# A change to a kernel

A Trainium2 kernel in raw Bass. Each change is traced through the code before it is run; then its result is given, and at the end why.

## The inputs

From the reference program:

~~~python
kernel_name = 'mk_adaln_d2_jaxref_r8_a43de1'
~~~

The reference program's inputs, by name, type and shape:

~~~text
L0_attn_x: float32 [8, 256, 256]
L0_attn_w_qkv: float32 [256, 6144]
L0_attn_w_out: float32 [2048, 256]
L0_ffn_lut: float32 [16]
L0_ffn_gate_idx: int32 [688, 256]
L0_ffn_up_idx: int32 [688, 256]
L0_ffn_down_idx: int32 [256, 688]
L0_c: float32 [8, 256]
L0_wmod: float32 [256, 1536]
L1_attn_Wqkv: float32 [256, 768]
L1_attn_Wproj: float32 [256, 256]
L1_attn_lambda_q1: float32 [8]
L1_attn_lambda_k1: float32 [8]
L1_attn_lambda_q2: float32 [8]
L1_attn_lambda_k2: float32 [8]
L1_ffn_gate_w: float32 [8, 256]
L1_ffn_w1: float32 [8, 352, 256]
L1_ffn_w2: float32 [8, 256, 176]
L1_c: float32 [8, 256]
L1_wmod: float32 [256, 1536]
~~~

## The kernel

This version passes the check below. Parts that the changes do not touch are left out, as marked.

~~~python
from contextlib import ExitStack
import concourse.bass as bass
from concourse import mybir
F32 = mybir.dt.float32
F32R = mybir.dt.float32r
I32 = mybir.dt.int32
ALU = mybir.AluOpType
ACT = mybir.ActivationFunctionType
AX = mybir.AxisListType.X
P = 128
B, T, C = 8, 256, 256
CC = C // P
TT = T // P
H0, D0 = 16, 128
SCALE0 = D0 ** -0.5
LUT, INTER = 16, 688
FK = -(-INTER // P)
FP = FK * P
H1, D1 = 16, 8
SCALE1 = D1 ** -0.5
# ... lines 21 to 23 left out
EI = E1 * I1
EK = EI // P
NARROW_AT = {0: (1, 0), 2: (1, 1), 4: (2, 0), 6: (2, 1), 8: (3, 0), 10: (3, 1)}
DIFF_AT = 7
PREP_AT = 10
STEPS = 4 * B
OFF = 8
PIECE = 1024
RING = 3
NEG = -(2.0 ** 100)
FLAT_B = 2 * CC * FP + FK * C
PART = -(-FLAT_B // (B - 1) // 4) * 4
NB = -(-FLAT_B // PIECE)
NGU = -(-2 * CC * EI // PIECE)
def repeat(ap, axis, n):
    ap = ap.unsqueeze(axis)
    shape = list(ap.shape)
    shape[axis] = n
    return ap.broadcast_to(shape)
def last_user(k, slots, chunks):
    return k - slots if k >= slots else max(j for j in range(chunks) if j % slots == k % slots) - chunks
def program(nc, x_in, c_t0, c_t1, wmod0, wmod1, wqkv0, wout0, lut_b, ffn_idx, w_c, w_vp, lam_v, gatew, w_gu, w_d, out,
            phases=4):
    ctx = ExitStack()
    with ctx:
# ... lines 49 to 51 left out
        def sem(name, events=1, head=0):
            made = ctx.enter_context(nc.semaphore(name))
            per[name], ahead[name] = events, head
            names[id(made)] = name
            return made
        def at(s, step, n=0):
            name = names[id(s)]
            return step * per[name] + (n + 1 + ahead[name])
        names = {}
        bank = [ctx.enter_context(nc.psum_tensor(f"bank{i}", [P, 512], F32)) for i in range(8)]
        tr_ps, y_ps = bank[6], bank[7]
# ... lines 63 to 66 left out
        raw = sb("raw", [P, RING, PIECE])
# ... lines 68 to 83 left out
        work = sb("work", [P, 2048])
# ... lines 85 to 108 left out
        euler = sb("euler", [P, TT, E1])
        r_l = sb("r_l", [P, TT, E1])
        r_e = sb("r_e", [P, TT, E1])
# ... lines 112 to 114 left out
        W = sb("W", [P, 32768], F32R)
# ... lines 116 to 118 left out
        pt = sb("pt", [P, 2, 2, TT, T], F32R)
# ... lines 120 to 127 left out
        WB = W[:, 0:2 * FLAT_B].rearrange("p (l n) -> p l n", l=2)
# ... lines 129 to 132 left out
        WC = W[:, C0:C0 + 8192].rearrange("p (l m c n) -> p l m c n", l=2, m=4, c=CC)
        WVP = W[:, C0 + 8192:C0 + 10240].rearrange("p (l n) -> p l n", l=2)
# ... lines 135 to 137 left out
        WGU = W[:, G0:G0 + 4 * CC * EI].rearrange("p (l n) -> p l n", l=2)
        WG1 = WGU[:, :, 0:CC * EI].rearrange("p l (c n) -> p l c n", c=CC)
        WU1 = WGU[:, :, CC * EI:2 * CC * EI].rearrange("p l (c n) -> p l c n", c=CC)
        WDD = W[:, 0:2 * EK * C].rearrange("p (l n) -> p l n", l=2)
        WD1 = WDD.rearrange("p l (k n) -> p l k n", k=EK)
        sel = W[0:E1, G0 + 4 * CC * EI:G0 + 4 * CC * EI + EI]
        gur = pt
        def gu_slot(k, part):
            return pt[:, k % 2, part, k // 2 % 2, :]
        sg = work[:, 0:512].rearrange("p (s n) -> p s n", s=2)
        guf = work[:, 512:1024].rearrange("p (s n) -> p s n", s=2)
        def gated(k):
            return work[:, (512, 768, 1536, 1792)[k % 4]:][:, 0:T]
        pc = work[:, 0:1536].rearrange("p (s m n) -> p s m n", s=2, m=2)
        v1 = work[:, 1536:2048].rearrange("p (t n) -> p t n", t=TT)
        ptf = raw[:, 2, 0:768].rearrange("p (s n) -> p s n", s=2)
# ... lines 154 to 160 stand in the diff
        comb_r = qk[0:E1, 0, :, 0, :]
        s_const = sem("s_const")
        s_pool = sem("s_pool")
        raw_in = [sem(f"raw_in{i}") for i in range(RING)]
# ... lines 165 to 209 left out
        def slot(n):
            return raw[:, n % RING, :].rearrange("p (c n) -> p c n", c=4 if pieces[n][0] == "o" else CC)
        flat = raw[:, :, :].rearrange("p s n -> p (s n)")
        idx = flat[:, 0:PART].bitcast(I32)
# ... lines 214 to 219 stand in the diff
                return WO[:, part, 4 * g:4 * (g + 1), :]
            if kind == "v":
                return WV[:, part, :, 512 * g:512 * (g + 1)]
            return WQK[:, part, :, "qk".index(kind), 512 * g:512 * (g + 1)]
        qk_full, qk_hi, qk_lo = sem("qk_full", H0), sem("qk_hi", H0), sem("qk_lo", H0, OFF)
        s_full, s_max, s_exp = sem("s_full", H0), sem("s_max", H0), sem("s_exp", H0, OFF)
        s_rden, s_norm = sem("s_rden", H0), sem("s_norm", H0)
        pt_full, pt_hi, pt_lo = sem("pt_full", H0), sem("pt_hi", H0), sem("pt_lo", H0, OFF)
        o_full, o_hi, o_lo = sem("o_full", H0), sem("o_hi", H0), sem("o_lo", H0, OFF)
# ... lines 229 to 235 stand in the diff
        entry = sem("entry", LUT, OFF)
        pchain = sem("pchain", LUT - 1, OFF)
        pchain2 = sem("pchain2")
        dec_out_1 = sem("dec_out_1")
        bc_hi = sem("bc_hi")
        wc_ok, wd_ok, lam_ok, lam_exp, lane_ok = (sem(n) for n in ("wc_ok", "wd_ok", "lam_ok", "lam_exp", "lane_ok"))
        gu_full, gu_silu, gu_mul = sem("gu_full", FK), sem("gu_silu", FK), sem("gu_mul", FK, OFF)
        gu_hi, gu_lo, down_done = sem("gu_hi", FK), sem("gu_lo", FK, OFF), sem("down_done", FK, OFF)
        eg_full, eg_silu, eg_up, eg_mul = (
            sem("eg_full", EK), sem("eg_silu", EK), sem("eg_up", EK, OFF), sem("eg_mul", EK, OFF))
        eg_hi, eg_lo, edown = sem("eg_hi", EK), sem("eg_lo", EK, OFF), sem("edown", EK, OFF)
# ... lines 247 to 252 stand in the diff
        e_full, e_max, e_exp, e_diff = sem("e_full", H1), sem("e_max", H1), sem("e_exp", H1, OFF), sem("e_diff", H1)
        e_rec, e_rat = sem("e_rec", H1), sem("e_rat", H1)
        t_full, t_ok, av_done = sem("t_full", H1), sem("t_ok", H1, OFF), sem("av_done", H1, OFF)
# ... lines 256 to 258 left out
        def narrow_ps(g, m):
            return tr_ps if (g, m) == (0, 1) else bank[0]
        @block.sync
        def _(sp):
            sp.sem_inc(x_store, 16)
            sp.sem_inc(x_load, 16)
            x9 = x_in.rearrange("(s t p) c -> s p t c", t=TT, p=P)
            sp.dma_start(x_cur[:, :, :], x9[0]).then_inc(x_first, 16)
            for n, (kind, g) in enumerate(pieces):
# ... lines 268 to 273 left out
                sp.dma_start(slot(n), piece(kind, g)).then_inc(raw_in[n % RING], 16)
# ... lines 275 to 277 left out
            for first, last in ((0, min(3, phases) * B), (3 * B, phases * B)):
# ... lines 279 to 281 left out
                with sp.Fori(first, last) as s:
                    sp.wait_ge(x_moved, at(x_moved, s))
                    sp.sem_inc(sp_carrier, 1)
                    dst = x_steps[s + B] if first == 0 else out_steps[s - 3 * B]
                    sp.dma_start(dst, x_out[:, :, :]).then_inc(x_store, 16)
                    sp.dma_start(x_next[:, :, :], x_steps[s + 2]).then_inc(x_load, 16)
                    sp.wait_ge(x_store, at(x_store, s, 15))
                    sp.sem_inc(sp_carrier, 1)
# ... lines 290 to 294 left out
        def _(pool):
# ... lines 296 to 303 left out
            pool.sem_inc(pchain, OFF)
            def rstd_stage(s):
                pool.wait_ge(var_ok, at(var_ok, s))
                nc.gpsimd.tensor_tensor(rstd[:, :], ve[:, :], mhalf[:, 0:TT], ALU.pow).then_inc(rstd_ok, 1)
# ... lines 308 to 323 left out
            pool.sem_inc(dec_out_1, 1)
            ffn_parts = ffn_idx.rearrange("p (b n) -> b p n", b=B)
            pool.dma_start(idx, ffn_parts[0]).then_inc(idx_in, 16)
            with pool.Fori(1, B) as b:
                for j in range(1, LUT):
                    pool.wait_ge(entry, at(entry, b - 1, j))
                    if j > 1:
                        pool.sem_inc(p_carrier, 1)
# ... lines 332 to 334 left out
                pool.sem_inc(p_carrier, 1)
                pool.dma_start(ffn_w.rearrange("p (b n) -> b p n", b=B - 1)[b - 1], decoded).then_inc(dec_out, 16)
                pool.dma_start(idx, ffn_parts[b]).then_inc(idx_in, 16)
                pool.wait_ge(dec_out, b * 16)
# ... lines 339 to 402 stand in the diff
                        pool.dma_start(x_early, x_steps[2 * B + b + 1]).then_inc(early_in, 16)
                    if b:
                        pool.wait_ge(d_read, at(d_read, b - 1))
                        nc.gpsimd.tensor_tensor(square[:, :, :], y_t[:, :, :], y_t[:, :, :], ALU.mult
                                                ).then_inc(d_square, 1)
                        pool.wait_ge(rms_in, at(rms_in, b - 1))
                        nc.gpsimd.tensor_tensor(ssum[:, :], ssum[:, :], mhalf[:, :], ALU.pow).then_inc(rms_ok, 1)
                        pool.wait_ge(rms_ok, at(rms_ok, b - 1))
# ... lines 411 to 439 stand in the diff
                    pool.sem_inc(p_carrier, 1)
                    pool.wait_ge(x_store, at(x_store, 2 * B + b + 1, 15))
                    pool.sem_inc(p_carrier, 1)
                    pool.dma_start(x_early, x_steps[3 * B + b + 1]).then_inc(early_in, 16)
                    rstd_stage(b + 3 * B + 1)
                    router(b + 1)
        @block.scalar
        def _(act):
            act.sem_inc(s_exp, OFF)
            act.sem_inc(e_exp, OFF)
            act.sem_inc(t_ok, OFF)
            act.sem_inc(v1_ok, OFF)
            act.sem_inc(y_ev, OFF)
# ... lines 453 to 456 left out
            def split(x):
                n = pieces.index(x)
                act.wait_ge(raw_in[n % RING], 16 * (n // RING + 1))
                act.activation(wa(x, 0), slot(n), ACT.Copy, scale=SCALE0 if x[0] == "q" else 1.0).then_inc(raw_hi, 1)
# ... lines 461 to 467 left out
            def finish(s, y_ps=y_ps, ready=None):
                if ready:
                    done, batch, last_one = ready
                    act.wait_ge(done, at(done, batch, last_one))
# ... lines 472 to 484 left out
            def head_step(b, i, cur=True, prev=True):
                if cur:
                    act.wait_ge(qk_full, at(qk_full, b, i))
                    nc.scalar.activation(qk[:, i % 2, 0].rearrange("p m n -> p (m n)"), bank[i % 2][:, :], ACT.Copy
                                         ).then_inc(qk_hi, 1)
                if cur and i == H0 - 1:
                    prep(b + 1)
                n = i - 3
                if n >= 0 and cur or n < 0 and prev:
                    act.wait_ge(o_full, at(o_full, b, n))
                    act.wait_ge(proj_done, at(proj_done, b, n - 4))
                    nc.scalar.activation(ot[:, n % 4, 0, :], bank[4][:, 0:T], ACT.Copy).then_inc(o_hi, 1)
                n = i - 1
                if n >= 0 and cur or n < 0 and prev:
                    act.wait_ge(s_max, at(s_max, b, n))
                    for t in range(TT):
                        last = nc.scalar.activation(probs[:, n % 2, t, :], bank[2][:, t * T:(t + 1) * T], ACT.Exp,
                                                    bias=nmax[:, n % 2, t:t + 1], accum_out=den[:, n % 2, t:t + 1])
                    last.then_inc(s_exp, 1)
                if cur and i % 2 == 0:
                    act.wait_ge(v_full, at(v_full, b, i // 2))
                    nc.scalar.activation(v[:, i // 4 % 2, 0, i // 2 % 2, :], bank[5][:, :], ACT.Copy).then_inc(v_hi, 1)
                n = i - 2
                if n >= 0 and cur or n < 0 and prev:
                    act.wait_ge(pt_full, at(pt_full, b, n))
                    nc.scalar.activation(pt[:, n % 2, 0].rearrange("p t n -> p (t n)"), bank[3][:, :], ACT.Copy
                                         ).then_inc(pt_hi, 1)
                if i == 3 and prev:
                    finish(b - 1, ready=(proj_done, b - 1, H0 - 1))
            nc.scalar.activation(warm[:, :], mhalf[:, 0:1], ACT.Exp)
            for i in range(H0):
                head_step(0, i, prev=False)
                for x in late_pieces.get(i, []):
                    if x not in mods:
                        split(x)
# ... lines 520 to 532 stand in the diff
                    if k == 4 and cur:
                        prep(b + B + 1, bank[4])
# ... lines 535 to 539 left out
                    if n >= 0 and cur or n < 0 and prev:
                        act.wait_ge(gu_mul, at(gu_mul, b, n))
                        act.wait_ge(down_done, at(down_done, b, last_user(n % FK, 4, FK) - (n < 0) * FK))
                        nc.scalar.activation(gu_slot(n % FK, 0), guf[:, n % 2, :], ACT.Copy).then_inc(gu_hi, 1)
# ... lines 544 to 550 left out
            if phases > 2:
# ... lines 552 to 556 left out
                def head_step(b, i, cur=True, prev=True, following=True):
                    n = i - 2
                    if n >= 0 and cur or n < 0 and prev:
                        act.wait_ge(t_full, at(t_full, b, n))
                        act.wait_ge(av_done, at(av_done, b, n - 2))
                        nc.scalar.activation(ptf[:, n % 2, :], bank[4][:, 0:384], ACT.Copy).then_inc(t_ok, 1)
                    if i == 2 and cur:
                        act.wait_ge(v1_full, at(v1_full, b))
                        act.wait_ge(av_done, at(av_done, b - 1, H1 - 1))
                        nc.scalar.activation(v1[:, :, :].rearrange("p t n -> p (t n)"), tr_ps[:, :], ACT.Copy
                                             ).then_inc(v1_ok, 1)
                    if cur and i in NARROW_AT:
                        narrow(b, *NARROW_AT[i])
                    if i == 15 and following:
                        narrow(b + 1, 0, 1)
                    if i == PREP_AT + 2 and cur:
                        prep(b + 2 * B + 1)
                    if cur:
                        act.wait_ge(e_max, at(e_max, b, i))
                        for t in range(TT):
                            keys = (t + 1) * P
                            ps = bank[(1, 3)[i % 2] if t else (2, 5)[i % 2]]
                            for m in range(2):
                                last = nc.scalar.activation(pc[:, i % 2, m, t * P:t * P + keys],
                                                            ps[:, m * keys:(m + 1) * keys], ACT.Exp,
                                                            bias=nmax1[:, i % 2, t, m:m + 1],
                                                            accum_out=den1[:, i % 2, t, m:m + 1])
                        last.then_inc(e_exp, 1)
                    if i == DIFF_AT + 2 and prev:
                        finish(b + 2 * B - 1, tr_ps)
                    if i == 13 and following:
# ... lines 588 to 594 stand in the diff
                for i in range(H1):
                    head_step(0, i, prev=False)
                with act.Fori(1, B - 1) as b:
                    for i in range(H1):
# ... lines 599 to 606 stand in the diff
                        act.wait_ge(cbt_full, at(cbt_full, b))
                        act.wait_ge(bc_full, at(bc_full, b - 1, EK - 1))
                        nc.scalar.activation(comb_r[:, 0], bank[3][0:E1, 0:T], ACT.Copy).then_inc(cb_hi, 1)
                    if k == 3 and prev:
                        finish(b + 3 * B - 1, ready=(edown, b - 1, EK - 1))
# ... lines 612 to 617 left out
                    n = k - 2
                    if n >= 0 and cur or n < 0 and prev:
# ... lines 620 to 626 stand in the diff
                        chunk(b, k)
                for k in range(4):
                    chunk(B, k, cur=False)
        @block.vector
        def _(dve):
            seq = [0]
            def link(ins):
                seq[0] += 1
                ins.then_inc(dchain, 1)
                dve.wait_ge(dchain, seq[0])
            for s_ in (qk_lo, pt_lo, o_lo, v_lo, x_moved, d_read, entry, gu_lo, eg_lo, gu_mul, eg_mul, eg_up, c_ok, cb_lo):
                dve.sem_inc(s_, OFF)
            link(nc.vector.memset(mod[:, STEPS:, :], 0.0))
            def table(l):
                dve.wait_ge(mod_ps, 3 * (l + 1))
                part = mod[:, 2 * B * l:2 * B * (l + 1), :]
                src = (bank[0], tr_ps)[l][:, 0:96].rearrange("p (u k b) -> p u b k", u=2, k=6)
# ... lines 644 to 731 left out
            def head_step(b, i, cur=True, prev=True):
# ... lines 733 to 777 left out
                if n >= 0 and cur or n < 0 and prev:
                    dve.wait_ge(pt_hi, at(pt_hi, b, n))
                    nc.vector.tensor_tensor(pt[:, n % 2, 1].rearrange("p t n -> p (t n)"), bank[3][:, :],
                                            pt[:, n % 2, 0].rearrange("p t n -> p (t n)").bitcast(F32),
                                            ALU.subtract).then_inc(pt_lo, 1)
# ... lines 783 to 791 left out
            for i in range(H0):
                head_step(0, i, prev=False)
# ... lines 794 to 798 left out
            with dve.Fori(1, B) as b:
                for i in range(H0):
# ... lines 801 to 812 stand in the diff
                    if cur:
                        dve.wait_ge(gu_lo, at(gu_lo, b, k - 2))
                        dve.wait_ge(gu_silu, at(gu_silu, b, k))
                        nc.vector.tensor_tensor(guf[:, k % 2, :], sg[:, k % 2, :], bank[k % 4][:, T:2 * T], ALU.mult
                                                ).then_inc(gu_mul, 1)
                    n = k - 1
                    if n >= 0 and cur or n < 0 and prev:
                        dve.wait_ge(gu_hi, at(gu_hi, b, n))
                        nc.vector.tensor_tensor(gu_slot(n % FK, 1), guf[:, n % 2, :],
                                                gu_slot(n % FK, 0).bitcast(F32), ALU.subtract).then_inc(gu_lo, 1)
# ... lines 823 to 826 left out
                    if k == 1 and cur:
                        dve.wait_ge(early_in, at(early_in, b, 15))
                        dve.sem_inc(carrier, 1)
# ... lines 830 to 839 left out
            if phases > 2:
# ... lines 841 to 848 left out
                def output(b, stage):
                    if stage == 0:
                        dve.wait_ge(av_done, at(av_done, b, H1 - 1))
                        r1 = repeat(rall_old[:, :, :].rearrange("p h t -> p t h"), 3, 16)
                        nc.vector.tensor_tensor(y_t[:, :, :].rearrange("p t (h d) -> p t h d", h=H1),
                                                y_ps[:, :].rearrange("p (t h d) -> p t h d", t=TT, h=H1),
                                                r1, ALU.mult).then_inc(d_read, 1)
                    else:
# ... lines 857 to 860 left out
                        dve.sem_inc(carrier, 1)
# ... lines 862 to 864 left out
                def head_step(b, i, cur=True, prev=True, following=True):
                    if cur:
# ... lines 867 to 871 left out
                                                           ps[:, 0:2 * keys].rearrange("p (m n) -> p m n", m=2),
                                                           AX, ALU.max, negate=True)
# ... lines 874 to 881 stand in the diff
                    if i == 14 and following:
                        narrow(b + 1, 0, 0)
# ... lines 884 to 887 left out
                    if n >= 0 and cur or n < 0 and prev:
                        dve.wait_ge(e_exp, at(e_exp, b, n))
                        nc.vector.reciprocal(rall[:, n % H1, :, :], den1[:, n % 2, :, :]).then_inc(e_rec, 1)
                        dve.wait_ge(e_rec, at(e_rec, b, n))
                        nc.vector.scalar_tensor_tensor(out=ratio[:, n % 2, :], in0=den1[:, n % 2, :, 0],
                                                       scalar=nlam[:, 0:1], in1=rall[:, n % H1, :, 1], op0=ALU.mult,
                                                       op1=ALU.mult).then_inc(e_rat, 1)
                        dve.wait_ge(e_rat, at(e_rat, b, n))
                        for t in range(TT):
                            lo, hi = t * P, t * P + (t + 1) * P
# ... lines 898 to 908 left out
                    if i == PREP_AT - 1 and cur:
                        dve.wait_ge(early_in, at(early_in, b + B, 15))
                        dve.sem_inc(carrier, 1)
# ... lines 912 to 916 left out
                    if i == 15 and following:
# ... lines 918 to 920 left out
                for i in range(H1):
                    head_step(0, i, prev=False)
                with dve.Fori(1, B - 1) as b:
                    for i in range(H1):
# ... lines 925 to 934 stand in the diff
                                            ALU.max).then_inc(lg_max, 1)
                    dve.wait_ge(lg_max, at(lg_max, b))
                    nc.vector.tensor_tensor(r_l[:, :, :], bank[3][:, 0:TT * E1].rearrange("p (t e) -> p t e", t=TT),
                                            repeat(r_max[:, :], 2, E1), ALU.subtract).then_inc(lg_sub, 1)
                def router_weights(b):
                    dve.wait_ge(lg_exp, at(lg_exp, b))
# ... lines 941 to 961 left out
                def chunk(b, k, cur=True, prev=True):
# ... lines 963 to 968 left out
                    if cur:
                        dve.wait_ge(eg_silu, at(eg_silu, b, k))
                        dve.wait_ge(eg_lo, at(eg_lo, b, last_user(k, 4, EK)))
# ... lines 972 to 974 left out
                    if n >= 0 and cur or n < 0 and prev:
                        dve.wait_ge(bc_full, at(bc_full, b, n))
                        dve.sem_inc(carrier, 1)
# ... lines 978 to 981 left out
                    if n >= 0 and cur or n < 0 and prev:
                        dve.wait_ge(eg_hi, at(eg_hi, b, n))
                        nc.vector.tensor_tensor(gu_slot(n % EK, 1), gated(n % EK),
                                                gu_slot(n % EK, 0).bitcast(F32), ALU.subtract).then_inc(eg_lo, 1)
# ... lines 986 to 989 left out
                    if k == 3 and cur:
                        dve.wait_ge(early_in, at(early_in, b + 2 * B, 15))
                        dve.sem_inc(carrier, 1)
# ... lines 993 to 995 left out
                    if k == 7 and cur:
# ... lines 997 to 1005 stand in the diff
                        chunk(b, k)
# ... lines 1007 to 1009 left out
        def _(pe):
            for s_ in (proj_done, av_done, down_done, edown, bc_full):
                pe.sem_inc(s_, OFF)
            pe.wait_ge(c_silu, 1)
            def modulation(x):
                n = pieces.index(x)
                l, ps = int(x[0]), (bank[0], tr_ps)[int(x[0])]
                pe.wait_ge(raw_in[n % RING], 16 * (n // RING + 1))
# ... lines 1018 to 1053 left out
            def head_step(b, i, cur=True, prev=True):
# ... lines 1055 to 1126 left out
            if phases > 1:
                pe.wait_ge(raw2_used, NB)
# ... lines 1129 to 1159 left out
                    for k in range(FK):
                        chunk(b, k)
# ... lines 1162 to 1168 stand in the diff
                    if x == 0:
                        pe.wait_ge(c_ok, at(c_ok, b, 2 * g + m - 1 - ((g, m) in ((0, 1), (1, 0)))))
                    last = three(narrow_ps(g, m)[:, x * T:(x + 1) * T],
                                 lambda j, a: WC[:, a, 2 * m + x, j, g * P:(g + 1) * P],
# ... lines 1173 to 1180 left out
                def head_step(b, i, cur=True, prev=True, following=True):
                    if cur:
                        g, lo = i // 4, 32 * (i % 4)
                        if i % 4 == 0:
                            pe.wait_ge(c_ok, at(c_ok, b, 2 * g + 1))
                        pe.wait_ge(e_exp, at(e_exp, b, i - 2))
# ... lines 1187 to 1249 left out
                    if i == DIFF_AT + 1 and prev:
                        pe.wait_ge(dr_lo, at(dr_lo, b - 1))
                        for c in range(CC):
                            last = three(tr_ps[:, c * T:(c + 1) * T], lambda j, a: WP1[:, a, j, c * P:(c + 1) * P],
                                         lambda j, a: dr[:, a, j, :], CC)
                        last.then_inc(y_full, 1)
                    if i == DIFF_AT + 3 and prev:
# ... lines 1257 to 1259 left out
                for i in range(H1):
                    head_step(0, i, prev=False)
                with pe.Fori(1, B - 1) as b:
                    for i in range(H1):
# ... lines 1264 to 1271 stand in the diff
                    pe.wait_ge(h_hi, at(h_hi, b + 3 * B))
                    pe.wait_ge(cb_lo, at(cb_lo, b - 1))
                    for t in range(TT):
                        for c in range(CC):
                            last = nc.tensor.matmul(bank[3][:, t * E1:(t + 1) * E1], h_f[:, c, t * P:(t + 1) * P],
                                                    gw_sb[:, c, :], start=(c == 0), stop=(c == CC - 1))
                    last.then_inc(lg_full, 1)
                def weights_transposed(b):
                    pe.wait_ge(cb_ok, at(cb_ok, b))
                    for t in range(TT):
                        last = nc.tensor.transpose(bank[3][:, t * P:(t + 1) * P], comb[:, t, :], ident[:, :])
                    last.then_inc(cbt_full, 1)
                def spread(b, k):
                    k %= EK
                    pe.wait_ge(eg_mul, at(eg_mul, b, last_user(k, 2, EK)))
# ... lines 1287 to 1299 left out
                def chunk(b, k, cur=True, prev=True):
                    if cur:
                        if k == 0:
                            pe.wait_ge(h_ok, at(h_ok, b + 3 * B))
                        pe.wait_ge(eg_up, at(eg_up, b, last_user(k, 3, EK)))
# ... lines 1305 to 1320 left out
                        prep(b + 3 * B + 1, xn_early)
                    if k == 6 and cur:
# ... lines 1323 to 1332 stand in the diff
                for k in range(5):
                    chunk(B, k, cur=False)
# ... lines 1335 to 1369 left out
~~~

## The check

Each version is built for the chip and then run in the instruction-level simulator with its race detector on. The run must end, and the outputs must be finite and agree with the reference within bounds. A version can fail by a data race, a semaphore race, a deadlock, NaN or inf, wrong values, a read of memory that it has not written, or a refusal by the build. The simulator fills memory that was never written with NaN and refuses most reads of bytes that still belong to an earlier tile.

## Change 1, to the kernel above

~~~diff
--- before.py
+++ after.py
@@ -154,7 +154,7 @@
         x_early = spare[:, 0:512].rearrange("p (t n) -> p t n", t=TT)
         xn_early = spare[:, 512:1024].rearrange("p (t n) -> p t n", t=TT)
         square = spare[:, 1024:1536].rearrange("p (t n) -> p t n", t=TT)
-        dr = pt[:, 0]
+        dr = v[:, 0, :, :, T:2 * T]
         comb = work[:, 1024:1280].rearrange("p (t n) -> p t n", t=TT)
         r_gt = work[:, 1280:1408].rearrange("p (t e j) -> p t e j", t=TT, e=E1)
         r_eq = work[:, 1408:1536].rearrange("p (t e j) -> p t e j", t=TT, e=E1)
@@ -214,6 +214,8 @@
         decoded = flat[:, PART:2 * PART]
         def entries(j):
             return decoded if j == 0 else flat[:, (2 + j % 2) * PART:(3 + j % 2) * PART]
+        def raw_b(n):
+            return work[:, 1024:2048] if n == 3 else raw[:, n % 4, :]
         def wa(x, part):
             kind, g = x
             if kind == "o":
@@ -229,7 +231,7 @@
         v_full, v_hi, v_lo = sem("v_full", 8), sem("v_hi", 8), sem("v_lo", 8, OFF)
         proj_done = sem("proj_done", H0, OFF)
         ffn_w = nc.dram_tensor("ffn_w", (P, (B - 1) * PART), F32).ap()
-        raw2_in = [sem(f"raw2_in{i}") for i in range(RING)]
+        raw2_in = [sem(f"raw2_in{i}") for i in range(NB)]
         raw2_used = sem("raw2_used")
         small_in = sem("small_in")
         idx_in, dec_out = sem("idx_in"), sem("dec_out")
@@ -247,6 +249,7 @@
         bc_full = sem("bc_full", EK, OFF)
         lg_full, lg_max, lg_sub, lg_exp, cb_ok, cbt_full, cb_hi, cb_lo = (
             sem("lg_full"), sem("lg_max"), sem("lg_sub"), sem("lg_exp"), sem("cb_ok"), sem("cbt_full"), sem("cb_hi"), sem("cb_lo", 1, OFF))
+        comb_clear = sem("comb_clear")
         dr_chain, r_rec = sem("dr_chain", 6), sem("r_rec")
         v1_full, v1_ok = sem("v1_full"), sem("v1_ok", 1, OFF)
         c_full, c_hi, c_ok = sem("c_full", 8), sem("c_hi", 8), sem("c_ok", 8, OFF)
@@ -339,64 +342,62 @@
                 pool.sem_inc(dec_out_1, 1)
                 rstd_stage(b + 1)
             if phases > 1:
-                def load2(n, src, width):
-                    pool.dma_start(raw[:, n % RING, 0:width], src).then_inc(raw2_in[n % RING], 16)
                 pool.wait_ge(idx_in, 16 * B)
                 for n in range(NB):
-                    if n >= RING:
-                        pool.wait_ge(raw2_used, n - RING + 1)
-                    load2(n, ffn_w[:, n * PIECE:min((n + 1) * PIECE, FLAT_B)], min(PIECE, FLAT_B - n * PIECE))
-                chain = [0]
+                    lo, width = n * PIECE, min(PIECE, FLAT_B - n * PIECE)
+                    if n == 4:
+                        pool.wait_ge(raw2_used, 1)
+                    pool.dma_start(raw_b(n)[:, 0:width], ffn_w[:, lo:lo + width]).then_inc(raw2_in[n], 16)
+                count = {"chain": 0, "load": B}
                 def link(ins):
-                    chain[0] += 1
+                    count["chain"] += 1
                     ins.then_inc(pchain2, 1)
-                    pool.wait_ge(pchain2, chain[0])
-                def split_flat(n, dst, lo, width, done):
-                    link(nc.gpsimd.tensor_copy(dst[:, 0, lo:lo + width], raw[:, n % RING, 0:width]))
-                    link(nc.gpsimd.tensor_tensor(dst[:, 1, lo:lo + width], raw[:, n % RING, 0:width],
+                    pool.wait_ge(pchain2, count["chain"])
+                def load(place, src):
+                    pool.dma_start(place, src).then_inc(idx_in, 16)
+                    count["load"] += 1
+                    pool.wait_ge(idx_in, 16 * count["load"])
+                def load_split(place, src, dst, lo, width, done):
+                    place = place[:, 0:width]
+                    load(place, src)
+                    link(nc.gpsimd.tensor_copy(dst[:, 0, lo:lo + width], place))
+                    link(nc.gpsimd.tensor_tensor(dst[:, 1, lo:lo + width], place,
                                                  dst[:, 0, lo:lo + width].bitcast(F32), ALU.subtract))
                     pool.sem_inc(done, 1)
-                pool.wait_ge(raw2_used, NB)
-                pool.wait_ge(proj_done, at(proj_done, B - 1, H0 - 1))
-                load2(NB, w_c, 1024)
-                load2(NB + 1, w_vp, 1024)
-                later = [(w_gu, n * PIECE, min(PIECE, 2 * CC * EI - n * PIECE)) for n in range(NGU)]
+                def split_c(m):
+                    for c in range(CC):
+                        src = repeat(q[:, m, c].rearrange("p (h d) -> p h d", d=D1), 2, 4)
+                        hi = WC[:, 0, m, c].rearrange("p (h r d) -> p h r d", r=4, d=D1)
+                        lo = WC[:, 1, m, c].rearrange("p (h r d) -> p h r d", r=4, d=D1)
+                        link(nc.gpsimd.tensor_copy(hi, src))
+                        link(nc.gpsimd.tensor_tensor(lo, src, hi.bitcast(F32), ALU.subtract))
+                    pool.sem_inc(wc_ok, 1)
+                pool.wait_ge(raw2_used, 3)
+                q = raw[:, 2, :].rearrange("p (m c n) -> p m c n", m=4, c=CC)
+                load(raw[:, 2, :], w_c)
+                pool.wait_ge(qk_full, at(qk_full, B - 1, H0 - 1))
+                for m in (0, 2):
+                    link(nc.gpsimd.tensor_scalar(q[:, m], q[:, m], SCALE1, None, ALU.mult))
+                split_c(0)
                 for b in range(B):
                     pool.wait_ge(xn_ok, at(xn_ok, B + b))
+                    if b == 0:
+                        pool.wait_ge(proj_done, at(proj_done, B - 1, H0 - 1))
                     pool.wait_ge(x_store, at(x_store, b + 1, 15))
                     pool.dma_start(x_early, x_steps[B + b + 1]).then_inc(early_in, 16)
                     rstd_stage(B + b + 1)
-                    if b == 0:
-                        n = NB
-                        pool.wait_ge(raw2_in[n % RING], 16 * (n // RING + 1))
-                        q = raw[:, n % RING, :].rearrange("p (m c n) -> p m c n", m=4, c=CC)
-                        for m in (0, 2):
-                            link(nc.gpsimd.tensor_scalar(q[:, m], q[:, m], SCALE1, None, ALU.mult))
-                    if b in (0, 1):
-                        for m in (2 * b, 2 * b + 1):
-                            for c in range(CC):
-                                src = repeat(q[:, m, c].rearrange("p (h d) -> p h d", d=D1), 2, 4)
-                                hi = WC[:, 0, m, c].rearrange("p (h r d) -> p h r d", r=4, d=D1)
-                                lo = WC[:, 1, m, c].rearrange("p (h r d) -> p h r d", r=4, d=D1)
-                                link(nc.gpsimd.tensor_copy(hi, src))
-                                link(nc.gpsimd.tensor_tensor(lo, src, hi.bitcast(F32), ALU.subtract))
-                        pool.sem_inc(wc_ok, 1)
-                    if b == 2:
-                        n = NB + 1
-                        load2(NB + 2, *[w_gu[:, 0:PIECE], PIECE])
-                        pool.wait_ge(raw2_in[n % RING], 16 * (n // RING + 1))
-                        split_flat(n, WVP, 0, 1024, wc_ok)
-                    if b >= 2:
-                        k = b - 2
-                        n = NB + 2 + k
-                        if k + 1 < NGU:
-                            load2(n + 1, w_gu[:, (k + 1) * PIECE:min((k + 2) * PIECE, 2 * CC * EI)],
-                                  min(PIECE, 2 * CC * EI - (k + 1) * PIECE))
-                        pool.wait_ge(raw2_in[n % RING], 16 * (n // RING + 1))
-                        split_flat(n, WGU, k * PIECE, later[k][2], wd_ok)
+                    if b < 3:
+                        split_c(b + 1)
+                    if b == 3:
+                        load_split(raw[:, 0], w_vp, WVP, 0, PIECE, wc_ok)
             if phases > 2:
                 pool.wait_ge(down_done, at(down_done, B - 1, FK - 1))
+                def router(b):
+                    pool.wait_ge(lg_sub, at(lg_sub, b))
+                    nc.gpsimd.tensor_tensor(r_e[:, :, :], euler[:, :, :], r_l[:, :, :], ALU.pow).then_inc(lg_exp, 1)
                 for b in range(B + 1):
+                    if b == B:
+                        router(0)
                     if b < B:
                         pool.wait_ge(xn_ok, at(xn_ok, 2 * B + b))
                         pool.wait_ge(x_store, at(x_store, B + b + 1, 15))
@@ -411,29 +412,24 @@
                         yv = y_t[:, :, :].rearrange("p t (h d) -> p t h d", h=H1)
                         rr = repeat(ssum[:, :].rearrange("p (t h) -> p t h", t=TT), 3, 16)
                         nc.gpsimd.tensor_tensor(yv, yv, rr, ALU.mult).then_inc(d_ok, 1)
-                    if b == 0:
+                    if b < B:
+                        rstd_stage(2 * B + b + 1)
+                    if b < NGU // 2:
+                        for k in (2 * b, 2 * b + 1):
+                            lo, width = k * PIECE, min(PIECE, 2 * CC * EI - k * PIECE)
+                            load_split(raw[:, k % 2], w_gu[:, lo:lo + width], WGU, lo, width, wd_ok)
+                    if b == NGU // 2:
                         link(nc.gpsimd.memset(flat[0:E1, 0:EI], 1.0))
                         for cmp, base, sign in ((ALU.is_ge, 0, 1), (ALU.is_ge, I1 - 1, -1)):
                             link(nc.gpsimd.affine_select(out=flat[0:E1, 0:EI], in_=flat[0:E1, 0:EI], compare_op=cmp,
                                                          fill=0.0, base=base, pattern=[[sign, EI]],
                                                          channel_multiplier=-sign * I1))
                         link(nc.gpsimd.tensor_copy(sel, flat[0:E1, 0:EI]))
-                    if 1 <= b <= 3:
-                        lo = (b - 1) * PIECE
-                        width = min(PIECE, EK * C - lo)
-                        pool.dma_start(raw[:, b % 2, 0:width], w_d[:, lo:lo + width]).then_inc(idx_in, 16)
-                        pool.wait_ge(idx_in, 16 * (B + b))
-                        link(nc.gpsimd.tensor_copy(WDD[:, 0, lo:lo + width], raw[:, b % 2, 0:width]))
-                        link(nc.gpsimd.tensor_tensor(WDD[:, 1, lo:lo + width], raw[:, b % 2, 0:width],
-                                                     WDD[:, 0, lo:lo + width].bitcast(F32), ALU.subtract))
-                        pool.sem_inc(wd_ok, 1)
-                    if b < B:
-                        rstd_stage(2 * B + b + 1)
+                    if NGU // 2 < b <= NGU // 2 + 3:
+                        k = b - NGU // 2 - 1
+                        lo, width = k * PIECE, min(PIECE, EK * C - k * PIECE)
+                        load_split(raw[:, k % 2], w_d[:, lo:lo + width], WDD, lo, width, wd_ok)
             if phases > 3:
-                def router(b):
-                    pool.wait_ge(lg_sub, at(lg_sub, b))
-                    nc.gpsimd.tensor_tensor(r_e[:, :, :], euler[:, :, :], r_l[:, :, :], ALU.pow).then_inc(lg_exp, 1)
-                router(0)
                 pool.wait_ge(x_copy, 32)
                 with pool.Fori(0, B) as b:
                     pool.wait_ge(xn_ok, at(xn_ok, 3 * B + b))
@@ -520,13 +516,14 @@
             with act.Fori(1, B) as b:
                 for i in range(H0):
                     head_step(b, i)
-            for i in range(4):
-                head_step(B, i, cur=False)
+            for i in range(5):
+                if i < 4:
+                    head_step(B, i, cur=False)
+                if phases > 1:
+                    lo, width = i * PIECE, min(PIECE, FLAT_B - i * PIECE)
+                    act.wait_ge(raw2_in[i], 16)
+                    nc.scalar.activation(WB[:, 0, lo:lo + width], raw_b(i)[:, 0:width], ACT.Copy).then_inc(bc_hi, 1)
             if phases > 1:
-                for n in range(NB):
-                    lo, width = n * PIECE, min(PIECE, FLAT_B - n * PIECE)
-                    act.wait_ge(raw2_in[n % RING], 16 * (n // RING + 1))
-                    nc.scalar.activation(WB[:, 0, lo:lo + width], raw[:, n % RING, 0:width], ACT.Copy).then_inc(bc_hi, 1)
                 def chunk(b, k, cur=True, prev=True):
                     if k == 2 and prev:
                         finish(b + B - 1, ready=(down_done, b - 1, FK - 1))
@@ -588,7 +585,7 @@
                         narrow(b + 1, 0, 0)
                     if i == DIFF_AT and prev:
                         act.wait_ge(dt_full, at(dt_full, b - 1))
-                        nc.scalar.activation(dr[:, 0].rearrange("p c n -> p (c n)"), tr_ps[:, :], ACT.Copy
+                        nc.scalar.activation(dr[:, 0], tr_ps[:, :].rearrange("p (c n) -> p c n", c=CC), ACT.Copy
                                              ).then_inc(dr_hi, 1)
                 narrow(0, 0, 0)
                 narrow(0, 0, 1)
@@ -599,8 +596,6 @@
                         head_step(b, i)
                 for i in range(H1):
                     head_step(B - 1, i, following=False)
-                for i in range(DIFF_AT + 4):
-                    head_step(B, i, cur=False, following=False)
             if phases > 3:
                 def chunk(b, k, cur=True, prev=True):
                     if k == 1 and cur:
@@ -620,7 +615,13 @@
                         act.wait_ge(eg_mul, at(eg_mul, b, n))
                         act.wait_ge(edown, at(edown, b, last_user(n % EK, 4, EK) - (n < 0) * EK))
                         nc.scalar.activation(gu_slot(n % EK, 0), gated(n % EK), ACT.Copy).then_inc(eg_hi, 1)
+                def tail(*steps):
+                    for i in steps:
+                        head_step(B, i, cur=False, following=False)
+                tail(0, 1, 2)
                 for k in range(EK):
+                    if k == 3:
+                        tail(*range(3, DIFF_AT + 3))
                     chunk(0, k, prev=False)
                 with act.Fori(1, B) as b:
                     for k in range(EK):
@@ -801,12 +802,12 @@
                     head_step(b, i)
             for i in range(6):
                 head_step(B, i, cur=False)
+                if phases > 1 and i < NB:
+                    lo, width = i * PIECE, min(PIECE, FLAT_B - i * PIECE)
+                    dve.wait_ge(bc_hi, i + 1)
+                    nc.vector.tensor_tensor(WB[:, 1, lo:lo + width], raw_b(i)[:, 0:width],
+                                            WB[:, 0, lo:lo + width].bitcast(F32), ALU.subtract).then_inc(raw2_used, 1)
             if phases > 1:
-                for n in range(NB):
-                    lo, width = n * PIECE, min(PIECE, FLAT_B - n * PIECE)
-                    dve.wait_ge(bc_hi, n + 1)
-                    nc.vector.tensor_tensor(WB[:, 1, lo:lo + width], raw[:, n % RING, 0:width],
-                                            WB[:, 0, lo:lo + width].bitcast(F32), ALU.subtract).then_inc(raw2_used, 1)
                 def chunk(b, k, cur=True, prev=True):
                     if k == FK - 1 and cur:
                         prep_low(b + B + 1, free=(gu_full, b, FK - 1))
@@ -874,8 +875,8 @@
                         last.then_inc(e_max, 1)
                     if i == DIFF_AT + 1 and prev:
                         dve.wait_ge(dr_hi, at(dr_hi, b - 1))
-                        nc.vector.tensor_tensor(dr[:, 1].rearrange("p c n -> p (c n)"), tr_ps[:, :],
-                                                dr[:, 0].rearrange("p c n -> p (c n)").bitcast(F32), ALU.subtract
+                        nc.vector.tensor_tensor(dr[:, 1], tr_ps[:, :].rearrange("p (c n) -> p c n", c=CC),
+                                                dr[:, 0].bitcast(F32), ALU.subtract
                                                 ).then_inc(dr_lo, 1)
                     if i == DIFF_AT + 4 and prev:
                         finish(b + 2 * B - 1, late=True)
@@ -925,10 +926,7 @@
                         head_step(b, i)
                 for i in range(H1):
                     head_step(B - 1, i, following=False)
-                for i in range(DIFF_AT + 5):
-                    head_step(B, i, cur=False, following=False)
             if phases > 3:
-                link(nc.vector.memset(comb[:, :, :], 0.0))
                 def router_logits(b):
                     dve.wait_ge(lg_full, at(lg_full, b))
                     nc.vector.tensor_reduce(r_max[:, :], bank[3][:, 0:TT * E1].rearrange("p (t e) -> p t e", t=TT), AX,
@@ -997,9 +995,19 @@
                         router_logits(b + 1)
                     if k == 9 and cur:
                         router_weights(b + 1)
+                def tail(*steps):
+                    for i in steps:
+                        head_step(B, i, cur=False, following=False)
+                tail(0, 1)
                 router_logits(0)
+                tail(2)
+                nc.vector.memset(comb[:, :, :], 0.0).then_inc(comb_clear, 1)
+                dve.wait_ge(comb_clear, 1)
                 router_weights(0)
+                tail(3, 4)
                 for k in range(EK):
+                    if k == 3:
+                        tail(*range(5, DIFF_AT + 5))
                     chunk(0, k, prev=False)
                 with dve.Fori(1, B) as b:
                     for k in range(EK):
@@ -1162,7 +1170,7 @@
                 for k in range(4):
                     chunk(B, k, cur=False)
             if phases > 2:
-                pe.wait_ge(wc_ok, 3)
+                pe.wait_ge(wc_ok, 5)
                 def narrow(b, g, m, x):
                     if g == 0:
                         pe.wait_ge(h_ok, at(h_ok, b + 2 * B))
@@ -1264,8 +1272,6 @@
                         head_step(b, i)
                 for i in range(H1):
                     head_step(B - 1, i, following=False)
-                for i in range(DIFF_AT + 4):
-                    head_step(B, i, cur=False, following=False)
             if phases > 3:
                 pe.wait_ge(wd_ok, NGU + 3)
                 def router(b):
@@ -1323,10 +1329,19 @@
                         router(b + 1)
                     if k == EK - 1 and cur:
                         weights_transposed(b + 1)
+                def tail(*steps):
+                    for i in steps:
+                        head_step(B, i, cur=False, following=False)
+                tail(0, 1)
+                pe.wait_ge(e_exp, at(e_exp, B - 1, H1 - 1))
                 router(0)
-                weights_transposed(0)
+                tail(2)
                 for k in range(EK):
+                    if k == 3:
+                        tail(*range(3, DIFF_AT + 4))
                     chunk(0, k, prev=False)
+                    if k == 0:
+                        weights_transposed(0)
                 with pe.Fori(1, B) as b:
                     for k in range(EK):
                         chunk(b, k)
~~~

### Trace

1. Hunks in order.
- `dr` moves from `pt[:, 0]` to `v[:, 0, :, :, T:2 * T]`.
- `raw_b` places FFN piece 3 in `work[:, 1024:2048]` and the others in `raw` slots 0, 1, 2, 0.
- `raw2_in` becomes NB semaphores, and `comb_clear` is new.
- Pool: new FFN loads, `split_c(0)` before the `proj_done` wait, w_vp at b=3; w_gu, `sel` and w_d move into the layer-1 loop; `router(0)` moves to b=8.
- ACT and DVE: the WB split interleaves with the layer-0 tail, and `dr` operands are reshaped.
- ACT, DVE, PE: layer-1 tails interleave with chunks 0 to 2 of the expert phase. PE waits `wc_ok` 5.

2. Constants. FK=6, FP=768, FLAT_B=3072+1536=4608, NB=5 (last width 512), PART=660. The old `later[k][2]` with k up to 5 and three w_d pieces give NGU=6 and EK of 11 or 12, so EI is 1408 or 1536.

3. FFN loads. Piece 0, 1, 2 go to raw slots, 3 to work, and 4 to raw slot 0 after `pool.wait_ge(raw2_used, 1)`. That increment is DVE's, after its read of piece 0, which itself follows `bc_hi` 1, ACT's read. Each `raw2_in[n]` receives one DMA of 16, so no wait can be met by another DMA. Decode used flat 0 to 2640; `dec_out` and `idx_in` 128 are waited before the loads. Whether layer 0 uses `work[:, 1024:2048]` is in lines left out. The printed FFN users, `sg` 0:512 and `guf` 512:1024, do not meet it.

4. Does the interleaved WB split deadlock? ACT step i, then piece i; DVE step i, then `bc_hi` i+1. DVE piece i therefore needs ACT step i finished.
- ACT step 0 needs `s_max` of head 15 and DVE step 0 precedes its piece 0. Step 1 needs `pt_full` of 15.
- ACT step 2 needs `o_full` of 15, hence `pt_lo` of 15. DVE would have to make it by step 2. A lag above 3 would, in the steady loop, put it behind a next-step `qk_hi` wait if that wait stands first; the exact DVE lag is in lines left out.
- ACT step 3 waits `proj_done` of 15, hence `o_lo` of 15. A lag of 4 puts it in DVE step 3, behind only piece 2, which ACT has issued.
The printed lines show no cycle.

5. WB and WC against layer-0 weights. ACT now writes `WB` before `proj_done` of 15. It has already waited `qk_full(b, 15)` and the last `v_full` in program order, so QK and V weights there are free; output weights there would not be. Pool waits `qk_full` of 15 before `split_c(0)`, then `proj_done` before the remaining groups. The W layout is in lines left out, and nothing printed puts WO under WB or WC's m=0 blocks.

6. `idx_in` count. One load before the Fori and seven inside make 8, so `count["load"]` starts at B correctly. Every later `load` waits for its own 16 before the next, so no two DMAs share a wait in flight. w_c into raw slot 2 follows `raw2_used` 3: piece 2 is read by both engines. w_vp into slot 0 at b=3 needs piece 4 read, thus `raw2_used` 5; Pool waits only 3 there. It has also waited `xn_ok(B + 3)`, a value prepared within FFN chunk loops, and PE enters those only after `pe.wait_ge(raw2_used, NB)`. The chain orders it.

7. `wc_ok`: `split_c` 0 to 3 gives 4, w_vp the fifth; PE waits 5. `ptf` occupies raw slot 2, which holds `q`. ACT writes `ptf` only after `t_full`, after PE passed `wc_ok` 5, after the last split. Closed.

8. Layer-1 Pool loop. b=0,1,2 load k=0..5 in slots 0 and 1; b=3 builds `sel` in flat 0:EI, below 2048, clear of `ptf`; b=4,5,6 load w_d. `wd_ok` reaches 6+3=9, PE's value. At b=6 Pool needs only `d_read` of 5, so PE's wait before its tail is reachable. WDD overwrites WB after `down_done` of the last FFN chunk.

9. `dr` operands. `v[:, 0, :, :, 256:512]` has [P, part, 2, 256]; ACT and DVE now use [P, 2, 256] on both sides, and PE reads `dr[:, a, j, :]` as [P, 256]. DVE has one PSUM input, as the Trainium skill requires for VectorE. The move frees `pt`, which `gu_slot` writes during expert chunks 0 to 2. Other layer-1 uses of `v` are in lines left out.

10. Does `router(0)` overwrite bank 3 under the last scores? Head 15 uses bank 3 for t=1. `pe.wait_ge(e_exp, at(e_exp, B - 1, H1 - 1))` orders ACT's exp read, and `e_exp` follows `e_max`, DVE's read. `h_hi(24)` comes from `prep(b + 2 * B + 1)` with b=7.

11. `comb` is work 1024:1280, inside `pc` slot 1 (768:1536), which head 15 used. The memset follows `router_logits(0)`, hence `lg_full`. ACT's `t_full` lag is 2, so PE transposes head 15 by tail step 1, before router(0). The Trainium skill states that matmuls complete in program order, so `lg_full` covers the transpose. DVE's own differences precede that transpose, which reads them, so `lg_full` covers them too. `comb_clear` orders the memset before `router_weights`.

12. Other work reuse. `sg` (0:512) and `gated` 0, 1, 2 (512, 768, 1536) overwrite pc and v1. ACT writes `sg` after `eg_full` from PE chunk 0, which stands after PE tail(2). PE's tail step 2 fits av of head 15, ACT having given `t_ok` at its step 1. `gated` follows `eg_silu`. The first expert down product into `y_ps` needs `eg_hi` (lag 2) and `eg_lo`, so chunk 3 or later; PE's steps 3 to 10, with `dr_lo` behind `d_read`, stand before chunk 3.

13. Deadlock across the three tails.
- DVE `router_weights` waits `lg_exp`; Pool's router(0) at b=8 stands before the `d_read` wait of b=8 and needs only `lg_sub`, which DVE has issued.
- PE's `weights_transposed(0)` waits `cb_ok` after chunk 0. ACT's `cb_hi` is at chunk 1, and `prev=False` keeps lagged spreads out of chunk 0.
- ACT chunk 2 waits `eg_mul(0, 0)`. With a DVE lag of 3 it would sit behind DVE's tail(5..11), needing ACT's `dr_hi`. But in the Fori such a lag would put it behind `eg_silu(b, 3)`, issued by ACT only later, so the lag is at most 2.
- PE tail step 8 waits `dr_lo` from DVE step 8, after DVE chunk 2, which needs `bc_full` for an early chunk; PE's exact spread placement is in lines left out.
- Tail ends: ACT 9 covers `finish` at DIFF_AT+2, PE 10 covers DIFF_AT+3, DVE 11 covers DIFF_AT+4.

14. Names: `head_step` in each tail is still the layer-1 function; printed phase-4 code defines only `chunk` and router helpers. Three extra semaphores are few, the total being unseen.

15. Weighing: no printed line shows a failure. The riskiest new access is the `comb` memset over pc of head 15, closed by `lg_full` behind PE's transposes. Residual risk lies in hidden uses of `v`, `work` and W, and in the hidden lags. The forecast is a pass.

Verdict before the run: it passes the check (chance of passing: 73 in 100).

### Result

The version passed the check.

## Why change 1 passed

A near version failed with a semaphore race:

~~~text
SemaphoreRace: Activation (I-1120) waits for semaphore $152 raw2_in0 >= 16, which can be met by Pool (I-347) (incremented it to 16) and also by Pool (I-350) (incremented it to 32): on hardware the wait may pass after either.
~~~

From that version to this one (the hunks that bear on the fault; 7 others are left out):

~~~diff
--- before.py
+++ after.py
@@ -232,5 +232,5 @@
         proj_done = sem("proj_done", H0, OFF)
         ffn_w = nc.dram_tensor("ffn_w", (P, (B - 1) * PART), F32).ap()
-        raw2_in = [sem(f"raw2_in{i}") for i in range(RING)]
+        raw2_in = [sem(f"raw2_in{i}") for i in range(NB)]
         raw2_used = sem("raw2_used")
         small_in = sem("small_in")
@@ -347,5 +348,5 @@
                     if n == 4:
                         pool.wait_ge(raw2_used, 1)
-                    pool.dma_start(raw_b(n)[:, 0:width], ffn_w[:, lo:lo + width]).then_inc(raw2_in[n % RING], 16)
+                    pool.dma_start(raw_b(n)[:, 0:width], ffn_w[:, lo:lo + width]).then_inc(raw2_in[n], 16)
                 count = {"chain": 0, "load": B}
                 def link(ins):
@@ -521,5 +522,5 @@
                 if phases > 1:
                     lo, width = i * PIECE, min(PIECE, FLAT_B - i * PIECE)
-                    act.wait_ge(raw2_in[i % RING], 16 * (i // RING + 1))
+                    act.wait_ge(raw2_in[i], 16)
                     nc.scalar.activation(WB[:, 0, lo:lo + width], raw_b(i)[:, 0:width], ACT.Copy).then_inc(bc_hi, 1)
             if phases > 1:
~~~

The piece loads could most easily have broken. The rule, stated by the message, is that a wait must not be one that different increments can meet. The DMA page agrees: with two DMAs in flight on one semaphore, the later one's early engine completions can fill the count.

In the original kernel, `pool.wait_ge(raw2_used, n - RING + 1)` held piece 3 back until DVE had finished piece 0. DVE's piece 0 follows `bc_hi`, so ACT's wait had already passed.

The change puts piece 3 in `work[:, 1024:2048]` and waits only at `n == 4`, so pieces 0 to 3 are issued with nothing between them. The near version still used `raw2_in[n % RING]`. With RING 3, pieces 0 and 3 share `raw2_in0`, which fits I-347 and I-350, three ids apart, raising it to 16 and 32. ACT's `act.wait_ge(raw2_in[i % RING], 16 * (i // RING + 1))` for piece 0 asks for 16, and either can meet it.

Here `raw2_in` has NB, that is 5, semaphores. `.then_inc(raw2_in[n], 16)` raises each once, and `act.wait_ge(raw2_in[i], 16)` has one source. Piece 4 reuses raw slot 0 only after `pool.wait_ge(raw2_used, 1)`.

On a chip. No chip run of this version is shown, and a pass in the simulator leaves that open.

The trace in hindsight. The forecast was right. Step 3 decided it: one DMA of 16 per `raw2_in[n]`. It did not remark that the removed wait had been what made sharing safe.

Step 8, "needs only `d_read` of 5", is false: at b=6 Pool also waits `xn_ok`, `x_store`, `rms_in` and `rms_ok`. Step 14, "defines only `chunk` and router helpers", is false: PE also defines `weights_transposed` and `spread`, and ACT, DVE and PE each define `tail`. Step 1, "w_gu, `sel` and w_d move into the layer-1 loop", is false for two of the three: `sel` (at `b == 0`) and w_d (at `1 <= b <= 3`) already stood in that loop and only shift to later iterations; w_gu alone moves in.

Steps 3, 4, 5, 9 and 13 left doubts to left-out lines (layer-0 use of `work`, DVE lags, the W layout, uses of `v`, the spreads); step 12's "chunk 3 or later" is inferred. The pass settles these for the simulator.

To carry over. When a change lets more DMAs be in flight by giving one a new buffer and dropping a wait, recount how many in-flight transfers share each completion semaphore. A ring of semaphores sized for the old depth lets a later load meet an earlier wait.
